# A change to a kernel

A Trainium2 kernel in raw Bass. Each change is traced through the code before it is run; then its result is given, and at the end why.

## The inputs

From the reference program:

~~~python
kernel_name = 'mk_hybrid_d1_jaxref_r8_7645d6'
~~~

The reference program's inputs, by name, type and shape:

~~~text
L0_attn_a_x: float32 [8, 256, 128]
L0_attn_a_Wq: float32 [128, 128]
L0_attn_a_Wk: float32 [128, 128]
L0_attn_a_Wv: float32 [128, 128]
L0_attn_a_Wo: float32 [128, 128]
L0_attn_b_qkv_w: float32 [384, 128]
L0_attn_b_qkv_b: float32 [384]
L0_attn_b_proj_w: float32 [128, 128]
L0_attn_b_proj_b: float32 [128]
L0_ffn_router_w: float32 [64, 128]
L0_ffn_e_bias: float32 [64]
L0_ffn_Wg: float32 [64, 128, 64]
L0_ffn_Wu: float32 [64, 128, 64]
L0_ffn_Wd: float32 [64, 64, 128]
L0_ffn_SWg: float32 [128, 128]
L0_ffn_SWu: float32 [128, 128]
L0_ffn_SWd: float32 [128, 128]
~~~

## The kernel

This version passes the check below. Parts that the changes do not touch are left out, as marked.

~~~python
from contextlib import ExitStack
import concourse.bass as bass
from concourse import mybir
F32 = mybir.dt.float32
F32R = mybir.dt.float32r
ALU = mybir.AluOpType
ACT = mybir.ActivationFunctionType
AX_X = mybir.AxisListType.X
P = 128
B, N = 8, 256
T = B * N
TILES = T // P
H, HD = 16, 8
E, I = 64, 64
PAIRS = E // 2
GROUPS = 4
GT = T // GROUPS
GTILES = GT // P
LT = 2 * GTILES
UNITS = H // 2
CHUNKS = H // 4
# ... lines 22 to 30 left out
FF_TOK = 512
FF_STEPS = T // FF_TOK
FF_PAIR = 2 * FF_TOK
FF_PAIRS = (PAIRS + 1) * FF_STEPS // 2
SCALE_B = HD ** -0.5
AHEAD = UNITS + 5
# ... lines 37 to 46 left out
    def sync(self):
        self.eng.wait_ge(self.sem, self.n)
def hybrid(nc, x, consts, wA, wB, bqk, brow, rwT, wexp, out):
# ... lines 50 to 53 left out
    with ctx:
# ... lines 55 to 66 left out
        mv = [keep(f"mv{g}", [P, GTILES, 2]) for g in range(GROUPS)]
        std = [keep(f"std{g}", [P, GTILES]) for g in range(GROUPS)]
        rstd = [keep(f"rstd{g}", [P, GTILES]) for g in range(GROUPS)]
        S_QH, S_QL, S_KH, S_KL = range(4)
        sel = keep("sel", [P, 4, CHUNKS, 32], F32R)
        blk = keep("blk", [P, 4, HD])
        qbias = keep("qbias", [P, 1])
        kbias = keep("kbias", [P, 1])
        ident = cst[:, 0:P]
        vt = keep("vt", [P, TILES, VB])
        ps = ctx.enter_context(nc.psum_tensor("ps", [P, 8 * 512], F32))
        def bank(n, k=1):
            return ps[:, 512 * n:512 * (n + k)]
# ... lines 80 to 120 left out
        with ExitStack() as late:
# ... lines 122 to 130 left out
            b_off = [sl(f"b_off{g}", [P, GTILES]) for g in range(GROUPS)]
            with ExitStack() as att_b:
                def sb_(name, shape, dt=F32):
                    return att_b.enter_context(nc.sbuf_tensor(name, shape, dt))
                b_qt = sb_("b_qt", [P, CHUNKS, T], F32R)
                b_kt = sb_("b_kt", [P, CHUNKS, T], F32R)
# ... lines 137 to 216 left out
        s_stat = sem("stats_ready")
# ... lines 218 to 223 left out
        s_vc = sem("v_copied")
# ... lines 225 to 234 left out
        s_selR = sem("selected_right_in_psum")
        s_outL = sem("selected_left_copied")
        s_outR = sem("selected_right_copied")
# ... lines 238 to 261 left out
        s_u = sem("rope_products_ready")
# ... lines 263 to 265 left out
        s_ms = sem("b_max_split_ready")
# ... lines 267 to 277 left out
        s_boff = sem("b_offsets_ready")
# ... lines 279 to 303 left out
        s_res = sem("residual_added")
# ... lines 305 to 319 left out
        def gtok(g):
            return slice(g * GT, (g + 1) * GT)
        @block.sync
        def _(sp):
# ... lines 324 to 403 left out
            for c in range(FF_STEPS):
                sp.wait_ge(s_res, FF_STEPS + c + 1)
                tiles = slice(c * GTILES, (c + 1) * GTILES)
                sp.dma_start(out_tiles[:, tiles, :], X[:, tiles, :]).then_inc(s_out, 16)
            sp.wait_ge(s_out, 16 * FF_STEPS)
        @block.tensor
        def _(pe):
            def mm(o, l, r, start=True, stop=True, **kw):
                return pe.matmul(o, l, r, start=start, stop=stop, **kw)
# ... lines 413 to 415 left out
            def xn_transposed_a(g):
                pe.wait_ge(s_xn, g + 1)
                if g >= 2:
                    pe.wait_ge(s_vc, g - 1)
# ... lines 420 to 422 left out
            def project_a(g):
# ... lines 424 to 430 left out
                mm(bank(first), wn[:, 0:P], xT[g % 2][:, :])
                mm(bank(first + 1), wn[:, P:2 * P], xT[g % 2][:, :]).then_inc(s_qk, 1)
            def values_a(g):
                for t in range(GTILES):
                    last = mm(bank(6 + g % 2)[:, t * P:(t + 1) * P], xT[g % 2][:, t * P:(t + 1) * P],
                              wa[:, 2 * P:3 * P])
                last.then_inc(s_v, 1)
            def norms_a(g):
# ... lines 439 to 443 left out
                for k, sq in enumerate((sqq, sqk)):
                    for t in range(GTILES):
                        col = (k * GTILES + t) * H
                        last = mm(bank(g % 2)[:, col:col + H], sq[:, t * P:(t + 1) * P], heads[:, :])
                last.then_inc(s_nrm, 1)
            def select_half(half, steps):
                for n, (table, src) in enumerate(steps):
                    for c in (2 * half, 2 * half + 1):
                        last = mm(bank(4 + c), table[rows(c), :, :].rearrange("p j r -> p (j r)"), src[rows(c), :],
                                  start=(n == 0), stop=(n == len(steps) - 1), tile_position=(32 * c, 0))
                last.then_inc((s_selL, s_selR)[half], 1)
            def select_into(slot, half, steps):
                for n, (table, source) in enumerate(steps):
                    for c in (2 * half, 2 * half + 1):
                        last = mm(bank(SLOTS[slot] + c % 2), table[rows(c), :, :].rearrange("p j r -> p (j r)"),
                                  source[rows(c), :], start=(n == 0), stop=(n == len(steps) - 1),
                                  tile_position=(32 * c, 0))
                last.then_inc((s_selL, s_selR)[half], 1)
            def tables_transposed(g):
                pe.wait_ge(s_tab, g + 1)
                if g == 0:
                    pe.wait_ge(s_sel, 2)
                    pe.wait_ge(s_vc, GROUPS)
                else:
                    pe.wait_ge(s_outR, 3 * g - 1)
# ... lines 469 to 475 left out
            def select_q(g):
                q_steps = ((sel[:, S_QH], qh[g]), (sel[:, S_QL], ql[g]), (nsel[:, 0], tabT[0]))
# ... lines 478 to 486 left out
                else:
                    pe.wait_ge(s_outR, 3 * g)
                select_into(1, 1, q_steps)
            def select_k(g):
                k_steps = ((sel[:, S_KH], kh[g]), (sel[:, S_KL], kl[g]), (nsel[:, 1], tabT[1]))
# ... lines 492 to 498 left out
            def select_gk(g):
                pe.wait_ge(s_outL, 4 * g + 1)
                for v in range(4):
                    if v == 2:
                        pe.wait_ge(s_outR, 3 * g + 1)
                    last = mm(bank(SLOTS[v // 2] + v % 2), gks[:, v * P:(v + 1) * P], tabT[1][:, :])
                    if v % 2 == 1:
                        last.then_inc((s_selL, s_selR)[v // 2], 1)
            def select_gq(g):
                pe.wait_ge(s_outL, 4 * g + 2)
                mm(bank(SLOTS[2]), gqs[:, :], tabT[0][:, :]).then_inc(s_selL, 1)
# ... lines 510 to 524 left out
            def diff(U):
# ... lines 526 to 528 left out
                for mt in range(MT):
                    for i in range(2):
                        last = mm(bank(i)[:, mt * N:(mt + 1) * N], kt[rows(j0 + i), c, tok(s, mt * P, P)],
                                  qt[rows(j0 + i), c, tok(s)], tile_position=(32 * (j0 + i), 0))
                last.then_inc(s_D, 1)
            def recip(U):
# ... lines 535 to 537 left out
                for mt in range(MT):
                    for i in range(2):
                        last = mm(bank(2 + i)[:, mt * N:(mt + 1) * N], gk[rows(j0 + i), c, tok(s, mt * P, P)],
                                  gq[rows(j0 + i), tok(s)], tile_position=(32 * (j0 + i), 0))
                last.then_inc(s_G, 1)
            def pv(v, s, c, w, out, keys=range(MT)):
                for mt in keys:
                    for j in range(4):
                        h = 4 * c + j
                        col = (j * MT + mt) * N
                        last = mm(out[rows(j), :],
# ... lines 549 to 570 left out
            def o_projected(s):
                pe.wait_ge(s_oTs, s + 1)
                for m in range(MT):
                    last = mm(bank(7)[:, m * P:(m + 1) * P], oT[:, m * P:(m + 1) * P], wa[:, 3 * P:4 * P])
                last.then_inc(s_wo, 1)
            def samples_a():
                diff(0)
                recip(0)
                for s in range(B):
                    for u in range(UNITS):
                        U = s * UNITS + u
# ... lines 582 to 613 left out
            def rope_tables():
                pe.wait_ge(s_perm, 1)
                pe.wait_ge(s_xh, lap(0, 1, 0))
                mm(bank(0), perm[:, 0, :], rope_in[:, 0:GT])
                mm(bank(2), perm[:, 0, :], rope_in[:, GT:2 * GT])
                for r in range(2):
                    last = mm(bank(4)[:, 2 * r:2 * r + 2], perm[:, r, :], bqk_s[:, :])
                last.then_inc(s_nat, 1)
            def xn_transposed_b(g):
                pe.wait_ge(s_xn, GROUPS + g + 1)
                if g >= 1:
                    pe.wait_ge(s_u, 2 * g - 1)
# ... lines 626 to 628 left out
            def project_b(g):
                if g >= 1:
                    pe.wait_ge(s_vc, GROUPS + g)
                pe.wait_ge(s_xT, GROUPS + g + 1)
                mm(bank(1), w2[:, 0, 0, :], b_xT[g % 2][:, :])
                mm(bank(2), w2[:, 0, 1, :], b_xT[g % 2][:, :]).then_inc(s_p1, 1)
                if g >= 1:
                    pe.wait_ge(s_u, 2 * g)
                mm(bank(3), w2[:, 1, 0, :], b_xT[g % 2][:, :])
                mm(bank(0), w2[:, 1, 1, :], b_xT[g % 2][:, :]).then_inc(s_p2, 1)
            def values_b(g):
                pe.wait_ge(s_u, 2 * g + 1)
                for t in range(GTILES):
                    last = mm(bank(1)[:, t * P:(t + 1) * P], b_xT[g % 2][:, t * P:(t + 1) * P], wv_b[:, :])
                last.then_inc(s_v, 1)
            def select_q_b(g):
                pe.wait_ge(s_hi, GROUPS + g + 1)
                pe.wait_ge(s_lo, GROUPS + g + 1)
                q_steps = ((sel[:, S_QH], b_qh[g % 2]), (sel[:, S_QL], b_ql[g % 2]))
                pe.wait_ge(s_outL, 4 * GROUPS + 2 * g)
                select_half(0, q_steps)
                pe.wait_ge(s_outR, 3 * GROUPS + 2 * g)
                select_half(1, q_steps)
            def select_k_b(g):
                k_steps = ((sel[:, S_KH], b_kh[g % 2]), (sel[:, S_KL], b_kl[g % 2]))
                pe.wait_ge(s_outL, 4 * GROUPS + 2 * g + 1)
                select_half(0, k_steps)
# ... lines 656 to 661 stand in the diff
                xn_transposed_b(1)
# ... lines 663 to 674 stand in the diff
                          b_kt[rows(j0 + i), c, tok(s)], tile_position=(32 * (j0 + i), 0))
            def b_shifted_step(U, mt, i):
                s, c, j0 = U // UNITS, U % UNITS // 2, 2 * (U % 2)
                return mm(bank(2 + 2 * (U % 2) + i)[:, mt * N:(mt + 1) * N], b_kt[rows(j0 + i), c, tok(s, mt * P, P)],
                          q2[s % 2][rows(j0 + i), c, :], tile_position=(32 * (j0 + i), 0))
            def b_tiles(U, V):
                shifted, scores = 0 <= U < B * UNITS, V < B * UNITS
                if V == 0:
                    pe.wait_ge(s_outL, 4 * GROUPS + 2)
                    pe.wait_ge(s_outR, 3 * GROUPS + 2)
                if U == 0:
                    pe.wait_ge(s_outL, 6 * GROUPS)
                    pe.wait_ge(s_outR, 5 * GROUPS)
                if shifted and U % UNITS == 0:
                    pe.wait_ge(s_q2, 2 * (U // UNITS) + 2)
                if shifted and U >= 2:
                    pe.wait_ge(s_e, U - 1)
                for i in range(2):
                    if scores and V >= 1:
                        pe.wait_ge(s_mx, 2 * (V - 1) + i + 1)
                    for half in range(MT):
                        if scores:
                            last = b_score_step(V, half, i)
                            if half == MT - 1:
                                last.then_inc(s_s1, 1)
                        if shifted:
                            last = b_shifted_step(U, half, i)
                            if half == MT - 1 and i == 1:
                                last.then_inc(s_s2, 1)
            def b_max_transposed(s):
                pe.wait_ge(s_ms, s + 1)
                if s >= 1:
                    pe.wait_ge(s_q2, 2 * s)
                for nt in range(MT):
                    last = pe.transpose(bank(7)[:, nt * P:(nt + 1) * P], mtok[:, nt, :].bitcast(F32), ident)
                last.then_inc(s_mT, 1)
            def b_max_selected(s, half):
                if half == 0:
                    pe.wait_ge(s_mr, s + 1)
                else:
                    pe.wait_ge(s_q2, 2 * s + 1)
                for c in range(2):
                    last = mm(bank(7)[:, c * N:(c + 1) * N], mxs[:, 2 * half + c, :], mxT[:, :])
                last.then_inc(s_mq, 1)
            def b_max_step(V):
                s, at = (V - UNITS) // UNITS, (V - UNITS) % UNITS
                if V >= UNITS and at == 0:
                    b_max_transposed(s)
                elif V >= UNITS and at in (1, 2):
                    b_max_selected(s, at - 1)
            def pv_b(C, half):
                s, c = C // CHUNKS, C % CHUNKS
                pe.wait_ge(s_e, 2 * (C + 1))
                if C % 2 == 0 and half == 0 and C >= 2:
                    pe.wait_ge(s_bev, C // 2)
                last = pv(vt, s, c, wr[:, C % CHUNKS, :], bank(6)[:, c % 2 * N:(c % 2 + 1) * N], (half,))
# ... lines 731 to 738 stand in the diff
                    b_tiles(U, V)
                    if U >= 3:
                        pv_b((U - 3) // 2, (U - 3) % 2)
                    if V < (B + 1) * UNITS:
                        b_max_step(V)
            def o_of_b():
                def token_major(c, half):
                    if half == 1:
                        pe.wait_ge(s_on, B + 2 * c + 1)
                    elif c >= 2:
                        pe.wait_ge(s_ores, B + c - 1)
                    for r in range(8):
                        last = pe.transpose(bank(2 * (c % 2) + r // 4)[:, r % 4 * P:(r % 4 + 1) * P],
                                            o_all[:, c, :].rearrange("p (l r) -> p r l", r=16)[:, 8 * half + r, :],
                                            ident)
                    last.then_inc(s_oP, 1)
# ... lines 755 to 759 left out
                def projected(c):
                    pe.wait_ge(s_oTs, B + c + 1)
                    for j in range(4):
                        last = mm(bank(2 * (c % 2) + 1)[:, j * P:(j + 1) * P], b_oT[c % 2][:, j * P:(j + 1) * P],
# ... lines 764 to 785 left out
            def logits(f, i, g):
                pe.wait_ge(s_fxT, lap(f, i, g))
                for j in range(GTILES):
                    last = mm(bank(spare(f, i, g) + 1)[:, j * E:(j + 1) * E], f_xT[2 * i + g][:, j * P:(j + 1) * P],
# ... lines 790 to 798 left out
            def gate_up(n, slot, chunk, first):
                cols = slice(chunk * FF_TOK, (chunk + 1) * FF_TOK)
                hi, lo = whi[slot], wlo[slot]
                for b, read, done in ((0, s_sg, s_g), (1, s_h1, s_u_)):
                    if not first:
                        pe.wait_ge(read, n - 1)
                    for k, (l, r) in enumerate(((hi, xh), (hi, xl), (lo, xh))):
                        last = mm(bank(4 + 2 * (chunk % 2) + b), l[:, b * P:(b + 1) * P], r[:, cols],
                                  start=(k == 0), stop=(k == 2))
                    last.then_inc(done, 1)
            def prepare_f(f):
# ... lines 810 to 827 left out
                pe.wait_ge(s_xl, FF_STEPS * f + 2)
                pe.wait_ge(s_ws, (PAIRS + 1) * f + 1 + CR_WS)
                for c in range(2):
                    gate_up((PAIRS + 1) * FF_STEPS * f + c, 3, c, True)
                pe.wait_ge(s_z, f + 1)
                for k in range(24):
                    mm(bank(2 * (k % 2)), zr[:, 0:P], zr[:, :], start=True, stop=False, skip_group_check=True)
                pe.wait_ge(s_ch, lap(f, 0, 1) + CR_GRP)
                coefs_transposed(f, 1)
                for g in range(2):
                    pe.wait_ge(s_ch, lap(f, 1, g) + CR_GRP)
                    mm(bank(2 * g + 1), zr[:, 0:P], zr[:, :], start=True, stop=False, skip_group_check=True)
            def experts(f):
                s0 = (PAIRS + 1) * FF_STEPS * f
                w0 = (PAIRS + 1) * f
                p0 = FF_PAIRS * f
                def y(m, slot, side):
                    pe.wait_ge(s_hl, m + (1 + CR_HL))
                    ring = 2 * (slot % 2) + side
                    for k in range(2):
                        cols = slice(k * FF_TOK, (k + 1) * FF_TOK)
                        hi, lo = hh[ring][:, cols], hl[ring][:, cols]
                        for l, rhs in ((whi[slot], hi), (whi[slot], lo), (wlo[slot], hi)):
                            last = mm(bank(2 * side + k), l[:, 2 * P:3 * P], rhs, start=False, stop=False,
                                      skip_group_check=True)
                    last.then_inc(s_yd, 1)
                pe.wait_ge(s_xl, FF_STEPS * (f + 1))
                for c in range(2, FF_STEPS):
                    gate_up(s0 + c, 3, c, False)
                with pe.Fori(0, PAIRS // 4) as i:
                    for s in range(4):
                        pe.wait_ge(s_ws, i * 4 + (w0 + 2 + s + CR_WS))
                        for side in range(2):
                            for c in (2 * side, 2 * side + 1):
                                gate_up(i * (4 * FF_STEPS) + (s0 + (s + 1) * FF_STEPS + c), s, c, False)
# ... lines 863 to 865 left out
                for c in range(FF_STEPS):
                    pe.wait_ge(s_yT, FF_STEPS * f + c + 1)
# ... lines 868 to 871 left out
                pe.wait_ge(s_yP, FF_STEPS * (f + 1))
# ... lines 873 to 893 left out
        def _(act):
            st = Steps(act, s_act)
            def norm_std(stage, g):
                act.wait_ge(s_stat, GROUPS * stage + g + 1)
                act.activation(std[g][:, :], mv[g][:, :, 1], ACT.Sqrt, bias=eps_s[:, 0:1]).then_inc(s_std, 1)
            SLOTS = (2, 4, 6, 0)
            def xT_a(g):
                act.wait_ge(s_xnT, g + 1)
                act.activation(xT[g % 2][:, :], bank(6 + g % 2), ACT.Copy).then_inc(s_xT, 1)
# ... lines 903 to 908 left out
            def highs_a(g):
                act.activation(qh[g][:, :], bank(SLOTS[g % 2]), ACT.Copy)
                act.activation(kh[g][:, :], bank(SLOTS[g % 2] + 1), ACT.Copy).then_inc(s_hi, 1)
            def values_a(g):
# ... lines 913 to 915 left out
                act.activation(vt[:, g * GTILES:(g + 1) * GTILES, 0:H * VH]
                               .rearrange("p t (h c) -> p t h c", c=VH)[:, :, :, 0:HD],
                               bank(6 + g % 2).rearrange("p (t h d) -> p t h d", t=GTILES, d=HD), ACT.Copy
                               ).then_inc(s_vc, 1)
            def pair(slot):
                return bank(SLOTS[slot], 2).rearrange("p (c n) -> p c n", c=2)
            def table_a(g, k):
                act.wait_ge(s_tT, g + 1)
                act.activation(tabT[k][:, :], bank(SLOTS[2 if g == 0 else 3] + k), ACT.Copy
                               ).then_inc((s_tq, s_tk)[k], 1)
            def right_a(g, n):
                act.wait_ge(s_selR, 3 * g + n + 1)
                to = (qt, kt, gk)[n][:, 2:4, gtok(g)]
                if n == 2:
                    act.activation(to, pair(1), ACT.Copy).then_inc(s_outR, 1)
                else:
                    act.activation(to, pair((1, 3)[n]), ACT.Identity, bias=(qbias, kbias)[n][:, 0:1]).then_inc(s_outR, 1)
            def select_a(g, both):
# ... lines 934 to 937 left out
                act.activation(qt[:, 0:2, gtok(g)], pair(0), ACT.Identity, bias=qbias[:, 0:1]).then_inc(s_outL, 1)
# ... lines 939 to 941 left out
                act.activation(kt[:, 0:2, gtok(g)], pair(2), ACT.Identity, bias=kbias[:, 0:1]).then_inc(s_outL, 1)
# ... lines 943 to 945 left out
                act.activation(gk[:, 0:2, gtok(g)], pair(0), ACT.Copy).then_inc(s_outL, 1)
# ... lines 947 to 949 left out
                act.activation(gq[:, gtok(g)], bank(SLOTS[2]), ACT.Copy).then_inc(s_outL, 1)
            def prepare_a():
                act.preload_act_table_set("sqrt_and_others")
                act.wait_ge(s_eps, 1)
                norm_std(0, 0)
                xT_a(0)
                norm_std(0, 1)
# ... lines 957 to 959 left out
                norm_std(0, 2)
                norm_std(0, 3)
# ... lines 962 to 971 left out
            def samples_a():
                def logs(C, scale, bias, power):
                    w = rr[:, C % RR, :]
                    act.wait_ge(s_S, C + 1)
                    if bias is None:
                        st.do(act.activation(w, w, ACT.Ln))
                    else:
                        st.do(act.activation(w, w, ACT.Ln, scale=scale, bias=bias))
                    st.sync()
                    act.activation(w, w, ACT.Exp, scale=power).then_inc(s_W, 1)
                for half in range(2 * B):
# ... lines 983 to 987 left out
                    act.activation(e, xr[:, even % XR, :], ACT.Sqrt, bias=one_c[:, 0:1])
# ... lines 989 to 1001 left out
            def rope_tables():
                act.wait_ge(s_nat, 1)
                act.wait_ge(s_sgn, 1)
                act.activation(cos_s[:, :], bank(0), ACT.Copy)
                act.activation(sin_s[:, :], bank(2), ACT.Copy, scale=sgn[:, 0:1])
                act.activation(b2[:, :, :], bank(4)[:, 0:4].rearrange("p (r k) -> p r k", k=2), ACT.Copy
                               ).then_inc(s_natc, 1)
            def norm_apply_b(g):
                act.wait_ge(s_boff, g + 1)
                if g >= 2:
                    act.wait_ge(s_xnT, GROUPS + g - 1)
                for j in range(GTILES):
                    last = act.activation(b_xn[g % 2][:, j, :], X[:, g * GTILES + j, :], ACT.Identity,
                                          bias=b_off[g][:, j:j + 1], scale=rstd[g][:, j:j + 1])
                last.then_inc(s_xn, 1)
            def xT_b(g):
                act.wait_ge(s_xnT, GROUPS + g + 1)
                act.activation(b_xT[g % 2][:, :], bank(2), ACT.Copy).then_inc(s_xT, 1)
            def highs_b(g):
                for k, hi in enumerate((b_qh, b_kh)):
                    act.wait_ge(s_rope, 2 * g + k + 1)
                    last = act.activation(hi[g % 2][:, :], rope[k][:, :], ACT.Copy)
                last.then_inc(s_hi, 1)
            def select_q_b(g):
# ... lines 1026 to 1035 stand in the diff
                norm_apply_b(0)
# ... lines 1037 to 1047 stand in the diff
                    if g + 2 < GROUPS:
                        xT_b(g + 2)
                    select_k_b(g)
            def samples_b():
                def copy_out(n):
                    s, c = n // 2, n % 2 * 2
                    act.wait_ge(s_bpv, 2 * (n + 1))
                    act.activation(o_all[:, c:c + 2, tok(s)], bank(6).rearrange("p (c n) -> p c n", c=2), ACT.Copy
                                   ).then_inc(s_bev, 1)
                for U in range(B * UNITS + 3):
                    C = U // 2
                    if U < B * UNITS:
                        act.wait_ge(s_s2, U + 1)
                        if C >= CHUNKS:
                            act.wait_ge(s_bpv, C - CHUNKS + 1)
                        act.activation(wr[:, C % CHUNKS, U % 2 * UC:(U % 2 + 1) * UC], bank(2 + 2 * (U % 2), 2), ACT.Exp,
                                       scale=SCALE_B).then_inc(s_e, 1)
                    if U >= 6 and U % 4 == 2:
                        copy_out((U - 6) // 4)
            def o_of_b():
                for c in range(CHUNKS):
                    act.wait_ge(s_oT, B + c + 1)
                    act.activation(b_oT[c % 2][:, :], bank(2 * (c % 2)), ACT.Copy).then_inc(s_oTs, 1)
# ... lines 1071 to 1078 left out
            def f_norm_std(f, g):
                act.wait_ge(s_fstat, GROUPS * f + g + 1)
                act.activation(std[g][:, :], mv[g][:, :, 1], ACT.Sqrt, bias=eps_s[:, 0:1]).then_inc(s_fstd, 1)
            def f_norm_apply_group(f, g):
                act.wait_ge(s_foff, GROUPS * f + g + 1)
                for j in range(GTILES):
                    last = act.activation(f_xn[g][:, j, :], X[:, g * GTILES + j, :], ACT.Identity,
                                          bias=f_off[g][:, j:j + 1], scale=rstd[g][:, j:j + 1])
# ... lines 1087 to 1090 left out
            def f_norm_copy_group(f, i, g):
                act.wait_ge(s_fxnT, lap(f, i, g))
                act.activation(f_xT[2 * i + g][:, :], bank(spare(f, i, g)), ACT.Copy).then_inc(s_fxT, 1)
                act.activation(xh[:, group(i, g)], bank(spare(f, i, g)), ACT.Copy).then_inc(s_xh, 1)
# ... lines 1095 to 1102 left out
            def coef_copies(f, i):
                for g in range(2):
                    act.wait_ge(s_cT, lap(f, i, g))
                    act.wait_ge(s_cst[g], 16 * (2 * f + i) + CR_SCR)
                    act.activation(cT[g][:, :], bank(2 * g + 1)[0:E, :], ACT.Copy).then_inc(s_ch, 1)
# ... lines 1108 to 1112 left out
            def f_norm_apply_first(f):
                act.wait_ge(s_foff, 3)
                for j in range(GTILES):
                    last = act.activation(f_xn[2][:, j, :], X[:, 2 * GTILES + j, :], ACT.Identity,
                                          bias=f_off[2][:, j:j + 1], scale=rstd[2][:, j:j + 1])
                last.then_inc(s_fxn, 1)
            def f_norm_apply_last(f):
                act.wait_ge(s_foff, 4)
                for j in range(GTILES):
                    last = act.activation(f_xn[3][:, j, :], X[:, 3 * GTILES + j, :], ACT.Identity,
                                          bias=f_off[3][:, j:j + 1], scale=rstd[3][:, j:j + 1])
                last.then_inc(s_fxn, 1)
            def prepare_f(f):
# ... lines 1126 to 1145 left out
                for c in range(2):
                    silu((PAIRS + 1) * FF_STEPS * f + c, c, None)
                coef_copies(f, 1)
            def experts(f):
                s0 = (PAIRS + 1) * FF_STEPS * f
                def high(m, ring):
                    act.wait_ge(s_h, m + (1 + CR_H))
                    act.wait_ge(s_yd, m + (CR_YD - 3))
                    act.activation(hh[ring][:, :], hf[ring % 2][:, :], ACT.Copy).then_inc(s_hh, 1)
                p0 = FF_PAIRS * f
                for c in range(2, FF_STEPS):
# ... lines 1157 to 1159 left out
                with act.Fori(0, PAIRS // 4) as i:
                    for s in range(4):
                        for c in range(FF_STEPS):
                            n = i * (4 * FF_STEPS) + (s0 + (s + 1) * FF_STEPS + c)
# ... lines 1164 to 1169 left out
                for c in range(FF_STEPS):
                    act.wait_ge(s_yd, end - 1 + c // 2 + CR_YD)
                    act.activation(yT[:, c * FF_TOK:(c + 1) * FF_TOK], bank(c), ACT.Copy).then_inc(s_yT, 1)
                act.wait_ge(s_yT, FF_STEPS * (f + 1))
# ... lines 1174 to 1194 left out
        def _(pool):
# ... lines 1196 to 1199 left out
            def selectors():
                pool.memset(sel[:, :, :, :].rearrange("p s j r -> p (s j r)").bitcast(F32), 0.0)
# ... lines 1202 to 1219 left out
                pool.tensor_scalar(to_k[:, :, :, 6:7], of_k[:, :, :, 5:6], R_OVER, None, ALU.mult)
                pool.tensor_scalar(to_k[:, :, :, 7:8], of_k[:, :, :, 4:5], R_OVER, None, ALU.mult).then_inc(s_sel, 1)
                pool.wait_ge(s_blk, 1)
                twice = blk[:, :, :].unsqueeze(2).broadcast_to([P, 4, 2, HD])
                pool.tensor_copy(sel[:, S_QH, :, 0:16].rearrange("p j (k d) -> p j k d", d=HD), twice)
                pool.tensor_copy(sel[:, S_QL, :, 16:24], blk[:, :, :])
                for r in (0, 16):
                    pool.tensor_copy(sel[:, S_KH, :, r:r + HD], blk[:, :, :])
                pool.tensor_copy(sel[:, S_KL, :, 8:16], blk[:, :, :])
                pool.tensor_copy(nsel[:, 0, :, 24:26], blk[:, :, 6:8])
                pool.tensor_copy(nsel[:, 1, :, 26:28], blk[:, :, 6:8]).then_inc(s_sel, 1)
            def prepare_a():
# ... lines 1232 to 1234 left out
                pool.tensor_scalar(natural(wn[:, P:2 * P]), stacked(wa[:, P:2 * P]), -2.0, None, ALU.mult
# ... lines 1236 to 1261 left out
            def prepare_b():
                pool.memset(mtok[:, :, :].rearrange("p t n -> p (t n)").bitcast(F32), 0.0)
                pool.memset(mxs[:, :, :].rearrange("p c n -> p (c n)").bitcast(F32), 0.0).then_inc(s_pool, 1)
                for g in range(GROUPS):
                    for k in range(2):
                        pool.wait_ge(s_u, 2 * g + k + 1)
# ... lines 1268 to 1321 left out
        def _(dve):
            st = Steps(dve, s_dve)
            def norm_stats(stage, g, done):
                for j in range(GTILES):
                    st.do(dve.bn_stats(stats[g % GROUPS][:, j, :], X[:, g * GTILES + j, :]))
                st.sync()
                for j in range(GTILES):
                    last = dve.bn_aggr(mv[g][:, j, :], stats[g][:, j, :])
                last.then_inc(done, 1)
            def norm_scale(stage, g):
                dve.wait_ge(s_std, GROUPS * stage + g + 1)
                st.do(dve.reciprocal(rstd[g][:, :], std[g][:, :]))
            def norm_apply(g, to, done):
                for j in range(GTILES):
                    last = dve.tensor_scalar(to[:, j, :], X[:, g * GTILES + j, :], mv[g][:, j, 0:1],
                                             rstd[g][:, j:j + 1], ALU.subtract, ALU.mult)
                last.then_inc(done, 1)
            def blocks():
# ... lines 1340 to 1345 left out
                dve.tensor_tensor(kbias[:, :], an[:, 0:1], an[:, 1:2], ALU.add)
# ... lines 1347 to 1355 left out
            def tables_a(g):
# ... lines 1357 to 1362 left out
                st.do(dve.tensor_scalar(an[:, :], nrm, -1.0, 1.0, ALU.mult, ALU.add))
# ... lines 1364 to 1366 left out
                st.do(dve.scalar_tensor_tensor(an_abs[:, :], an[:, :], -1.0, an[:, :], ALU.mult, ALU.max))
# ... lines 1368 to 1378 left out
                dve.tensor_tensor(tb[:, :, 0:4].rearrange("p n (c e) -> p n c e", e=2),
                                  an_cls[:, :, :].unsqueeze(3).broadcast_to([P, cols, 2, 2]),
                                  an_hl[:, :, :].unsqueeze(2).broadcast_to([P, cols, 2, 2]),
                                  ALU.mult).then_inc(s_tab, 1)
            def pair(slot):
                return bank(SLOTS[slot], 2).rearrange("p (c n) -> p c n", c=2)
            def select_a(g):
                dve.wait_ge(s_tT, g + 1)
                dve.tensor_copy(tabT[1][:, :], bank(SLOTS[3] + 1)).then_inc(s_tk, 1)
                dve.wait_ge(s_selR, 3 * g + 1)
                dve.tensor_scalar(qt[:, 2:4, gtok(g)], pair(1), qbias[:, 0:1], None, ALU.add).then_inc(s_outR, 1)
                dve.wait_ge(s_selR, 3 * g + 2)
                dve.tensor_scalar(kt[:, 2:4, gtok(g)], pair(3), kbias[:, 0:1], None, ALU.add).then_inc(s_outR, 1)
                dve.wait_ge(s_selR, 3 * g + 3)
                dve.tensor_copy(gk[:, 2:4, gtok(g)], pair(1)).then_inc(s_outR, 1)
            def prepare_a():
                for g in range(GROUPS):
                    dve.wait_ge(s_x[g], 16)
                    norm_stats(0, g, s_stat)
                    if g == 0 or g == 1:
                        norm_scale(0, g)
# ... lines 1400 to 1403 left out
                for g in range(2, GROUPS):
                    norm_scale(0, g)
# ... lines 1406 to 1451 left out
            def route_experts(f, i):
                step(dve.tensor_tensor(mk[:, :, :].rearrange("p t (g e) -> p (t g) e", e=8), by_group,
                                       gm[:, :, :].rearrange("p t g -> p (t g)").unsqueeze(2)
                                       .broadcast_to([P, LT * 8, 8]), ALU.mult))
# ... lines 1456 to 1458 left out
                step(dve.scalar_tensor_tensor(wsel[:, :, :], mr[:, :, :], -BIG, sc[i][:, :, :], ALU.is_equal, ALU.mult))
# ... lines 1460 to 1464 left out
                dve.scalar_tensor_tensor(coef[:, :, :], wsel[:, :, :], ROUTE_SCALE,
                                         wrec[:, :].unsqueeze(2).broadcast_to([P, LT, E]),
                                         ALU.mult, ALU.mult).then_inc(s_cf, 1)
# ... lines 1468 to 1474 left out
            def f_offset(f, g):
                dve.wait_ge(s_fstd, GROUPS * f + g + 1)
                st.do(dve.reciprocal(rstd[g][:, :], std[g][:, :]))
                st.sync()
                dve.scalar_tensor_tensor(f_off[g][:, :], mv[g][:, :, 0], -1.0, rstd[g][:, :],
                                         ALU.mult, ALU.mult).then_inc(s_foff, 1)
            def f_scale(g):
                dve.wait_ge(s_fstd, g + 1)
                dve.reciprocal(rstd[g][:, :], std[g][:, :]).then_inc(s_foff, 1)
# ... lines 1484 to 1494 left out
            def rope_signs():
# ... lines 1496 to 1500 left out
                dve.tensor_scalar(sgn[:, :], sgn[:, :], -2.0, 1.0, ALU.mult, ALU.add).then_inc(s_sgn, 1)
# ... lines 1502 to 1516 left out
            def samples_a():
# ... lines 1518 to 1524 left out
                def ratio(U):
# ... lines 1526 to 1529 left out
                    dve.scalar_tensor_tensor(xr[:, C % XR, at], bank(2, 2), R_MAX, xr[:, C % XR, at],
                                             ALU.min, ALU.mult).then_inc(s_X, 1)
                def product(C):
# ... lines 1533 to 1535 left out
                    dve.scalar_tensor_tensor(rr[:, C % RR, :], xr[:, C % XR, :], 1.0, xr[:, C % XR, :],
                                             ALU.add, ALU.mult).then_inc(s_P, 1)
# ... lines 1538 to 1542 left out
                def normalise(s):
# ... lines 1544 to 1549 left out
                    dve.tensor_tensor(otok[:, :, :].rearrange("p m (h d) -> p m h d", d=HD), raw[:, :, :, 0:HD],
                                      rden[:, :, :].unsqueeze(3).broadcast_to([P, MT, H, HD]), ALU.mult
# ... lines 1552 to 1557 left out
                def residual(s):
                    dve.wait_ge(s_wo, s + 1)
                    xg = X[:, MT * s:MT * (s + 1), :]
                    dve.tensor_tensor(xg, xg, bank(7)[:, 0:N].rearrange("p (m d) -> p m d", d=P), ALU.add
                                      ).then_inc(s_ores, 1)
                for s in range(B):
                    for u in range(UNITS):
                        U = s * UNITS + u
                        clamp(U)
                        if u == 0 and s >= 3:
                            residual(s - 3)
# ... lines 1569 to 1579 left out
                residual(B - 3)
                dve.wait_ge(s_ores, B - 2)
                for g in range(3):
                    norm_stats(0, g, s_fstat)
# ... lines 1584 to 1592 left out
                residual(B - 2)
# ... lines 1594 to 1603 left out
                residual(B - 1)
                dve.wait_ge(s_ores, B)
                norm_stats(0, 3, s_fstat)
                f_offset(0, 3)
            def prepare_b():
                def rope_parts(g):
                    for k in range(2):
# ... lines 1611 to 1613 left out
                        dve.scalar_tensor_tensor(u1[k][:, :], bank(1 + 2 * k), b2[:, 0, k:k + 1], cos_s[:, :],
                                                 ALU.add, ALU.mult)
                        dve.scalar_tensor_tensor(u2[k][:, :], bank((2, 0)[k]), b2[:, 1, k:k + 1], sin_s[:, :],
                                                 ALU.add, ALU.mult).then_inc(s_u, 1)
                def v_biased(g):
                    dve.wait_ge(s_v, GROUPS + g + 1)
                    dve.tensor_tensor(vt[:, g * GTILES:(g + 1) * GTILES, 0:H * VH]
                                      .rearrange("p t (h c) -> p t h c", c=VH)[:, :, :, 0:HD],
                                      bank(1).rearrange("p (t h d) -> p t h d", t=GTILES, d=HD),
                                      bv_s[:, :].rearrange("p (h d) -> p h d", d=HD).unsqueeze(1)
                                      .broadcast_to([P, GTILES, H, HD]), ALU.add).then_inc(s_vc, 1)
                def lows_b(g):
                    dve.wait_ge(s_hi, GROUPS + g + 1)
                    for lo, hi, k in ((b_ql, b_qh, 0), (b_kl, b_kh, 1)):
                        last = dve.tensor_tensor(lo[g % 2][:, :], rope[k][:, :], hi[g % 2][:, :], ALU.subtract)
                    last.then_inc(s_lo, 1)
                def select_q_b(g):
                    dve.wait_ge(s_selR, 3 * GROUPS + 2 * g + 1)
                    dve.tensor_copy(b_qt[:, 2:4, gtok(g)], bank(6, 2).rearrange("p (c n) -> p c n", c=2)
                                    ).then_inc(s_outR, 1)
                def select_k_b(g):
                    dve.wait_ge(s_selR, 3 * GROUPS + 2 * g + 2)
                    dve.tensor_scalar(b_kt[:, 2:4, gtok(g)], bank(6, 2).rearrange("p (c n) -> p c n", c=2),
                                      kbias[:, 0:1], None, ALU.add).then_inc(s_outR, 1)
# ... lines 1638 to 1651 stand in the diff
                    for i in range(2):
                        dve.wait_ge(s_s1, 2 * U + i + 1)
                        dve.tensor_reduce(mx[:, c, j0 + i, :], bank(i).rearrange("p (t m) -> p t m", t=MT),
                                          AX_X, ALU.max).then_inc(s_mx, 1)
                def max_split(s):
                    dve.wait_ge(s_mx, 2 * UNITS * (s + 1))
                    if s >= 1:
                        dve.wait_ge(s_mT, s)
                    rows = mtok[:, :, :].rearrange("p t (j x) -> p t j x", x=32)[:, :, :, 0:8]
                    rows = rows.rearrange("p t j (c e) -> p t j c e", e=2)
                    whole = mx[:, :, :, :].rearrange("p c j t -> p t j c")
                    st.do(dve.tensor_scalar(rows[:, :, :, :, 0], whole, -1.0, None, ALU.mult))
                    st.sync()
                    for t in range(MT):
                        last = dve.scalar_tensor_tensor(rows[:, t, :, :, 1], whole[:, t], -1.0, rows[:, t, :, :, 0],
                                                        ALU.mult, ALU.subtract)
# ... lines 1668 to 1673 left out
                def shift(s, half):
# ... lines 1675 to 1678 left out
                    dve.tensor_tensor(q2[s % 2][:, cs, :], bank(7).rearrange("p (c n) -> p c n", c=2),
                                      b_qt[:, cs, tok(s)], ALU.add).then_inc(s_q2, 1)
                dve.wait_ge(s_sel, 3)
                for V in range((B + 1) * UNITS):
                    if UNITS <= V < B * UNITS and V % UNITS == 0:
                        dve.wait_ge(s_ms, V // UNITS)
                    if V < B * UNITS:
                        head_max(V)
                    s, at = V // UNITS - 1, V % UNITS
                    if at == UNITS - 1 and V < B * UNITS:
# ... lines 1689 to 1693 left out
            def o_of_b():
                def normalise(c, half):
# ... lines 1696 to 1703 left out
                    dve.tensor_tensor(b_otok[c % 2][:, :, :].rearrange("p j (r d) -> p r j d", d=HD)
                                      [:, 8 * half:8 * half + 8, :, :], raw[:, :, :, 0:HD],
                                      den.unsqueeze(3).broadcast_to([P, 8, 4, HD]), ALU.mult).then_inc(s_on, 1)
                def residual(c):
                    dve.wait_ge(s_wo, B + c + 1)
                    xg = X[:, 4 * c:4 * (c + 1), :]
                    dve.tensor_tensor(xg, xg, bank(2 * (c % 2) + 1).rearrange("p (t d) -> p t d", d=P), ALU.add
                                      ).then_inc(s_ores, 1)
                dve.wait_ge(s_pbx, 1)
                def stats_of(g):
                    dve.wait_ge(s_ores, B + g + 1)
                    norm_stats(0, g, s_fstat)
                for c in range(CHUNKS):
                    normalise(c, 0)
                    if c == 2:
                        stats_of(0)
                    elif c == 3:
                        stats_of(1)
                    if c >= 1:
                        residual(c - 1)
                    normalise(c, 1)
                    if c == 2:
                        f_offset(1, 0)
                f_offset(1, 1)
                dve.wait_ge(s_fxn, GROUPS + 1)
                dve.wait_ge(s_foff, GROUPS + 2)
                norm_apply(1, f_xn[1], s_fxn)
# ... lines 1731 to 1736 stand in the diff
                def gate_up(n, m, c):
                    if c % 2 == 0:
                        dve.wait_ge(s_hl, m + (CR_HL - 1))
                    dve.wait_ge(s_sg, n + 1)
                    dve.wait_ge(s_u_, n + 1)
                    dve.tensor_tensor(hf[c // 2][:, c % 2 * FF_TOK:(c % 2 + 1) * FF_TOK], sg[c % 2][:, :],
                                      bank(5 + 2 * (c % 2)), ALU.mult).then_inc(s_h1, 1)
                def low(m, ring):
                    dve.wait_ge(s_hh, m + 1)
                    dve.wait_ge(s_yd, m + (CR_YD - 3))
                    dve.tensor_tensor(hl[ring][:, :], hf[ring % 2][:, :], hh[ring][:, :], ALU.subtract).then_inc(s_hl, 1)
                def weigh(n, s, side):
                    dve.wait_ge(s_h1, n + 2)
                    dve.tensor_tensor(hf[side][:, :], hf[side][:, :], cbc[s][:, side * FF_PAIR:(side + 1) * FF_PAIR],
                                      ALU.mult).then_inc(s_h, 1)
                for side in range(2):
# ... lines 1753 to 1758 left out
                with dve.Fori(0, PAIRS // 4) as i:
                    for s in range(4):
                        for side in range(2):
                            n = i * (4 * FF_STEPS) + (s0 + (s + 1) * FF_STEPS + 2 * side)
                            m = i * 8 + (p0 + 2 * (s + 1) + side)
                            for k in range(2):
                                gate_up(n + k, m, 2 * side + k)
                            dve.wait_ge(s_cl[side][s], i * 32 + (8 * PAIRS * f + 32))
                            weigh(n, s, side)
                            low(m - 1, (2 * (s % 2) + side + 3) % 4)
                low(p0 + FF_PAIRS - 1, 3)
                def residual(c):
                    dve.wait_ge(s_yP, FF_STEPS * f + c + 1)
                    xg = X[:, c * GTILES:(c + 1) * GTILES, :]
                    dve.tensor_tensor(xg, xg, bank(4 + c).rearrange("p (t d) -> p t d", d=P),
                                      ALU.add).then_inc(s_res, 1)
                if f == 1:
                    for c in range(FF_STEPS):
                        residual(c)
                    dve.wait_ge(s_res, FF_STEPS * (f + 1))
                    return
# ... lines 1780 to 1794 stand in the diff
            prepare_a()
            dve.wait_ge(s_outR, 3 * GROUPS)
            meet(dve, 1)
            samples_a()
            prepare_f(0)
            dve.wait_ge(s_cf, 2)
            dve.wait_ge(s_wn, 3)
            dve.sem_inc(s_phase, 1)
            experts(0)
            prepare_b()
            samples_b()
            o_of_b()
            dve.wait_ge(s_ores, B + CHUNKS)
            dve.sem_inc(s_phase, 1)
            prepare_f(1)
            dve.wait_ge(s_phase, 5 * 4)
            dve.wait_ge(s_cf, 4)
# ... lines 1812 to 1819 left out
def _constants():
# ... lines 1821 to 1823 left out
    _, head, d = _feature_order()
# ... lines 1825 to 1872 left out
~~~

## The check

Each version is built for the chip and then run in the instruction-level simulator with its race detector on. The run must end, and the outputs must be finite and agree with the reference within bounds. A version can fail by a data race, a semaphore race, a deadlock, NaN or inf, wrong values, a read of memory that it has not written, or a refusal by the build. The simulator fills memory that was never written with NaN and refuses most reads of bytes that still belong to an earlier tile.

## Change 1, to the kernel above

~~~diff
--- before.py
+++ after.py
@@ -656,6 +656,7 @@
                 pe.wait_ge(s_outR, 3 * GROUPS + 2 * g + 1)
                 select_half(1, k_steps)
             def prepare_b():
+                keep_busy(0, 14)
                 xn_transposed_b(0)
                 project_b(0)
                 values_b(0)
@@ -663,12 +664,23 @@
                 for g in range(GROUPS):
                     if g + 1 < GROUPS:
                         project_b(g + 1)
+                    else:
+                        pe.wait_ge(s_u, 2 * GROUPS)
+                        pe.wait_ge(s_vc, 2 * GROUPS)
+                        b_tiles(-1, 0)
+                        keep_busy(2, 8)
                     select_q_b(g)
                     if g + 1 < GROUPS:
                         values_b(g + 1)
+                    else:
+                        keep_busy(2, 3)
+                        b_tiles(-1, 1)
                     if g + 2 < GROUPS:
                         xn_transposed_b(g + 2)
                     select_k_b(g)
+            def keep_busy(n, k):
+                for _ in range(k):
+                    mm(bank(n), sel[:, S_QH].rearrange("p c r -> p (c r)"), sel[:, :].rearrange("p s c r -> p (s c r)"))
             def b_score_step(U, nt, i):
                 s, c, j0 = U // UNITS, U % UNITS // 2, 2 * (U % 2)
                 return mm(bank(i)[:, nt * N:(nt + 1) * N], b_qt[rows(j0 + i), c, tok(s, nt * P, P)],
@@ -731,8 +743,10 @@
                 if half == MT - 1:
                     last.then_inc(s_bpv, 1)
             def samples_b():
-                for V in range(AHEAD):
+                for V in range(2, AHEAD):
                     b_tiles(-1, V)
+                    if V >= AHEAD - 3:
+                        keep_busy(2, 6)
                     b_max_step(V)
                 for U in range(B * UNITS + 3):
                     V = U + AHEAD
@@ -1026,10 +1040,18 @@
                 act.wait_ge(s_selL, 4 * GROUPS + 2 * g + 1)
                 act.activation(b_qt[:, 0:2, gtok(g)], bank(4, 2).rearrange("p (c n) -> p c n", c=2), ACT.Copy
                                ).then_inc(s_outL, 1)
+                if g == GROUPS - 1:
+                    act.wait_ge(s_selR, 5 * GROUPS - 1)
+                    act.activation(b_qt[:, 2:4, gtok(g)], bank(6, 2).rearrange("p (c n) -> p c n", c=2), ACT.Copy
+                                   ).then_inc(s_outR, 1)
             def select_k_b(g):
                 act.wait_ge(s_selL, 4 * GROUPS + 2 * g + 2)
                 act.activation(b_kt[:, 0:2, gtok(g)], bank(4, 2).rearrange("p (c n) -> p c n", c=2), ACT.Identity,
                                bias=kbias[:, 0:1]).then_inc(s_outL, 1)
+                if g == GROUPS - 1:
+                    act.wait_ge(s_selR, 5 * GROUPS)
+                    act.activation(b_kt[:, 2:4, gtok(g)], bank(6, 2).rearrange("p (c n) -> p c n", c=2), ACT.Identity,
+                                   bias=kbias[:, 0:1]).then_inc(s_outR, 1)
             def prepare_b():
                 norm_std(1, 0)
                 act.wait_ge(s_phase, 5 * 3)
@@ -1037,11 +1059,12 @@
                 norm_std(1, 1)
                 xT_b(0)
                 norm_apply_b(1)
-                norm_std(1, 2)
-                norm_std(1, 3)
                 xT_b(1)
                 for g in range(GROUPS):
                     highs_b(g)
+                    if g == 0:
+                        norm_std(1, 2)
+                        norm_std(1, 3)
                     if g + 2 < GROUPS:
                         norm_apply_b(g + 2)
                     select_q_b(g)
@@ -1638,14 +1661,19 @@
                 dve.wait_ge(s_phase, 5 * 3)
                 rope_parts(0)
                 v_biased(0)
+                for g in (2, 3):
+                    dve.wait_ge(s_res, g + 1)
+                    norm_stats(1, g, s_stat)
                 for g in range(GROUPS):
                     lows_b(g)
+                    if g == 0:
+                        b_offset(2)
+                        b_offset(3)
                     if g + 1 < GROUPS:
                         rope_parts(g + 1)
-                    select_q_b(g)
-                    if g + 1 < GROUPS:
+                        select_q_b(g)
                         v_biased(g + 1)
-                    select_k_b(g)
+                        select_k_b(g)
             def samples_b():
                 def head_max(U):
                     c, j0 = U % UNITS // 2, 2 * (U % 2)
@@ -1731,6 +1759,11 @@
                 stats_of(2)
                 residual(CHUNKS - 1)
                 stats_of(3)
+            def b_offset(g):
+                norm_scale(1, g)
+                st.sync()
+                dve.scalar_tensor_tensor(b_off[g][:, :], mv[g][:, :, 0], -1.0, rstd[g][:, :],
+                                         ALU.mult, ALU.mult).then_inc(s_boff, 1)
             def experts(f):
                 s0 = (PAIRS + 1) * FF_STEPS * f
                 p0 = FF_PAIRS * f
@@ -1780,15 +1813,12 @@
                 dve.wait_ge(s_hl, FF_PAIRS + CR_HL)
                 dve.sem_inc(s_phase, 1)
                 residual(0)
-                for c in range(FF_STEPS):
+                for c in range(2):
                     dve.wait_ge(s_res, c + 1)
                     norm_stats(1, c, s_stat)
-                    if c + 1 < FF_STEPS:
-                        residual(c + 1)
-                    norm_scale(1, c)
-                    st.sync()
-                    dve.scalar_tensor_tensor(b_off[c][:, :], mv[c][:, :, 0], -1.0, rstd[c][:, :],
-                                             ALU.mult, ALU.mult).then_inc(s_boff, 1)
+                    residual(c + 1)
+                    b_offset(c)
+                residual(3)
             dve.sem_inc(s_hl, CR_HL)
             dve.sem_inc(s_h, CR_H)
             dve.memset(eps_s[:, :], 1e-5).then_inc(s_eps, 1)
~~~

### Trace

1. The hunks in order.
 - PE `prepare_b`: `keep_busy(0, 14)` on bank 0. At g = 3 new waits on `s_u` and `s_vc`, `b_tiles(-1, 0)`, `keep_busy(2, 8)`, then after `select_q_b(3)` `keep_busy(2, 3)` and `b_tiles(-1, 1)`.
 - PE `keep_busy`: matmuls of `sel` into bank n.
 - PE `samples_b`: starts at V = 2; `keep_busy(2, 6)` for V = 10, 11, 12.
 - ACT `select_q_b`/`select_k_b`: at g = 3 they also evacuate banks 6, 7 into `b_qt`/`b_kt[:, 2:4]`, on `s_selR` and `s_outR`.
 - ACT `prepare_b`: `norm_std(1, 2)` and `(1, 3)` move behind `highs_b(0)`.
 - DVE `prepare_b`: stats of groups 2, 3 after `v_biased(0)`, `b_offset(2)`, `b_offset(3)` after `lows_b(0)`; both selects stop at g = 2.
 - DVE `b_offset` split out; the end of `experts(0)` does groups 0 and 1 only, then `residual(3)`.

2. `keep_busy(0, 14)`. The stationary is `sel[:, S_QH]`, 4·32 = 128 columns; the moving operand is 4·4·32 = 512 columns of F32R, so the output is 512 fp32, one bank. `sel` is zeroed by `pool.memset(sel...)` and PE already waited `s_sel` 2. Is bank 0 still being read? Its last printed reader is ACT's `yT` copy of `bank(c)`, and PE waits `s_yT` to `FF_STEPS*f + c + 1` for every c. The DVE residuals read banks 4 to 7. Closed.

3. DVE tail of `experts(0)`. `residual(0)`; c = 0: wait `s_res` 1, stats 0, `residual(1)`, `b_offset(0)`; c = 1: wait 2, stats 1, `residual(2)`, `b_offset(1)`; then `residual(3)`. Stats 2 and 3 later wait `s_res` 3 and 4. `s_stat` still climbs 5, 6, 7, 8 and `s_boff` 1, 2, 3, 4 in group order. Banks 6 and 7, read by `residual(2)` and `(3)`, are next written by `select_q_b(0)`, which waits `s_lo` 5, incremented after the wait for `s_res` 4. That holds.

4. Can the moved norms deadlock? ACT: `highs_b(0)` gives `s_hi` 5, then `norm_std(1, 2)` waits `s_stat` 7. DVE: stats 2, 3 precede `lows_b(0)`, which waits `s_hi` 5; then `b_offset(2)` waits `s_std` 7, which ACT gives next. ACT's `norm_apply_b(2)` waits `s_boff` 3. `xT_b(1)` needs only `s_xnT` 6, and PE's `xn_transposed_b(1)` needs `s_u` 1. No cycle.

5. PE at g = 3, `b_tiles(-1, 0)`: banks 0 and 1. `s_u` 8 covers the reads of banks 0 to 3 by `rope_parts(3)`, and `s_vc` 8 covers `v_biased(3)` on bank 1; DVE issues both at g = 2, so the waits are reachable. The tile waits `s_outL` 18 and `s_outR` 14, which is group 0's q and k, and sample 0's tokens lie in group 0. Bank 2 for `keep_busy(2, 8)`: `xT_b(3)` was awaited through `s_xT` 8 in `project_b(3)`, and the rope read through `s_u`. Clean.

6. `b_tiles(-1, 1)` waits `s_mx` 1 and 2. DVE gets there after `lows_b(3)`, which needs only `s_hi` 8; in `samples_b` it waits `s_sel` 3 and `s_s1` 1 and 2, already given by tile 0. PE's `select_q_b(3)` before it needs `s_lo` 8 from `lows_b(3)`. It progresses. In `samples_b` V runs on from 2, so `s_s1` keeps its count: after V = 1 it is 4. Bank 2 in `keep_busy(2, 6)` has no reader before U = 0, and PE is the only writer.

7. `s_outR` now has two incrementers in this phase. DVE gives 13 to 18. ACT gives 19 after `s_selR` 19, which PE produces only after waiting `s_outR` 18. ACT gives 20 after `s_selR` 20, behind PE's wait for 19. No wait can be met by a different set of increments.

8. The new ACT read at g = 3, k part: `act.wait_ge(s_selR, 5 * GROUPS)`, then an activation reading `bank(6, 2)`, that is banks 6 and 7 in full, incrementing `s_outR` to 20. The removed DVE copy read the same banks. Question: who waits for this read before bank 7 is written again?

 The first later writer of bank 7 is `b_max_transposed(0)`, which transposes into `bank(7)[:, nt * P:(nt + 1) * P]`, columns 0 to 255. `b_max_step(V)` calls it at V = UNITS = 8. Its waits are `s_ms` 1 and, only for s >= 1, `s_q2`.

9. Following PE from `select_k_b(3)` to that point: `b_tiles(-1, V)` for V = 2 to 8. U = -1, so the `U == 0` waits (`s_outL` 24, `s_outR` 20) are skipped; V is not 0; only `s_mx` 2(V-1)+i+1 is waited. The wait for `s_outR` 20 first occurs at U = 0, V = 13, after the bank 7 writes at V = 8, 9 and 10.

10. Does `s_ms` carry the order? `max_split(0)` on DVE waits `s_mx` 16, which comes from `head_max(0..7)`, which waits `s_s1` from PE score matmuls. In the kernel before the change DVE itself did `select_k_b(3)` ahead of `head_max`, so `s_ms` implied that banks 6 and 7 were read. That link left with the `select_k_b(g)` now inside `if g + 1 < GROUPS`. The final lines of `max_split`, where `s_ms` is incremented, are left out; the printed chain contains only PE and DVE. ACT, after `select_k_b(3)`, goes to `samples_b` and blocks on `s_s2` 1, signalling nothing but `s_outR` 20 and `s_outL` 24.

 Thus ACT's read of bank 7 and PE's transposes into bank 7 have no ordering on the printed lines. In the usual timing the ACT copy ends long before the eighth unit, so values would likely survive, yet nothing enforces it. The Trainium skill's PSUM page says TensorE and ScalarE on one bank and quadrant need semaphore guarding by bank.

11. The q part at g = 3 is different: PE's `select_k_b(3)` waits `s_outR` 19 before rewriting banks 6 and 7. Bank 6's next writer, `pv_b`, comes at U = 3, after the U = 0 waits. The `b_qt` columns of group 3 are read for samples 6 and 7, also after them. These close.

12. Weighing: semaphore counts, banks 0 to 2 and the moved norms hold. The one open place is bank 7 between ACT's last key evacuation and `b_max_transposed(0)`; a detector working by ordering should report it whatever the timing. The forecast is a data race, with the residual doubt in the omitted lines of `max_split`.

Verdict before the run: it fails with a data race (chance of passing: 12 in 100).

### Result

The version failed with a data race.

~~~text
PsumBankConflict: PSUM bank conflict (core 0): PE WRITE(ps) and the earlier Activation READ(ps) both use PSUM bank 7, partitions 0-31, and nothing orders them: the earlier instruction is Activation instruction #435 and engine PE is only synchronized with Activation instructions through #433.
Prior Instruction I-4765 : ACT Activation wait:S[selected_right_in_psum]>=20 out=[dt.float32r@b_kt_set+5632:[[8192, 128], [2048, 2], [1, 512]]] in=[dt.float32@ps_set+3072:[[4096, 128], [1, 1024]], dt.float32@kbias_set:[[1, 128], [1, 1]], 1, 0] func=ActivationFunctionType.Identity  update:S[selected_right_copied]++1
Current Instruction I-2508 :  PE Matmult wait:S[b_max_split_ready]>=1 out=[dt.float32@ps_set+3584:[[4096, 128], [1, 128]]] in=[dt.float32@cst_set:[[128, 128], [1, 128]], dt.float32@mtok_set:[[256, 128], [1, 128]]] start_tensor_calc=True stop_tensor_calc=True is_transpose=True tile_size=(128, 128) tile_position=(0, 0) 
~~~

## Trying a fix

Steps 8 to 10 found this fault. The message's Activation read, which waits `selected_right_in_psum` 20, is the new group 3 key copy; PE's bank 7 write, which waits `b_max_split_ready` 1, is the transpose of sample 0. That transpose needs a wait for `s_outR` 20.

~~~diff
--- before.py
+++ after.py
@@ -716,4 +716,6 @@
             def b_max_transposed(s):
                 pe.wait_ge(s_ms, s + 1)
+                if s == 0:
+                    pe.wait_ge(s_outR, 5 * GROUPS)
                 if s >= 1:
                     pe.wait_ge(s_q2, 2 * s)
~~~

ACT raises `s_outR` to 20 on completing the key copy, so PE's first bank 7 transpose now follows it. PE has issued the selection behind `s_selR` 20 long before V = 8, so the new wait closes no cycle. Banks 4 to 6 are rewritten only after the U = 0 waits, and samples 6 and 7 read group 3 later still. The remaining risk is a second fault behind this one, in left-out lines. Chance of passing: 88 in 100.

The patched version passed the check.

The run confirms that `pe.wait_ge(s_outR, 5 * GROUPS)` at `s == 0` orders the reported pair, and that no other fault remains for the check; the patched version was not run on a chip. It cures the fault: the wait counts the key copy's own increment, and every line of change 1 stays. PE gives up only the freedom to begin the first transpose before that copy ends. The printed lines show no second place to mend.

## Why change 1 failed

The rule is in the message: two engines may use one PSUM bank and quadrant only where something orders them. By the Trainium skill's page "PSUM — Partial Sum Buffer", an overlap of such accesses raises `PSUM_COLLISION`, and colliding reads mostly return wrong data.

Before the change, DVE copied banks 6 and 7 ahead of `head_max`, so `s_ms` told PE that bank 7 had been read.

In the failing version twelve DVE reductions (V = 2 to 7) lie between PE's last key selection and the transpose, so an overlap on a chip looks unlikely; it was not run on one.

The trace in hindsight. The forecast before the run was right, for the reported cause. Steps 8 to 10 decided it and hold: the moved bank 7 read, the skipped `U == 0` waits, and `s_ms` reaching only DVE and PE on the printed lines.

Step 10 left a doubt about the left-out end of `max_split`. The message settles that nothing hidden there orders ACT before PE.

To carry over. When an access to a PSUM bank moves from one engine to another, find the neighbouring accesses to that bank and quadrant by other engines, reads included, and check that something orders each against the moved access; an order that rests only on the old engine's work no longer covers it.
